# A change to a kernel

A Trainium2 kernel in Tile for eight cores. Each change is traced through the code before it is run; then its result is given, and at the end why.

## The inputs

From the reference program:

~~~python
kernel_name = 'mk_decoder_postln_d1_seqx_r8_ff77a2'
~~~

The reference program's inputs, by name, type and shape, before any split over the cores:

~~~text
x: bfloat16 [128, 64, 128]
ctx_1024: bfloat16 [128, 64, 128]
L0_attn_W_in: bfloat16 [384, 128]
L0_attn_W_out: bfloat16 [128, 128]
L0_attn_ln_g: bfloat16 [128]
L0_attn_ln_b: bfloat16 [128]
L0_xattn_ln1_g: bfloat16 [128]
L0_xattn_ln1_b: bfloat16 [128]
L0_xattn_ln2_g: bfloat16 [128]
L0_xattn_ln2_b: bfloat16 [128]
L0_xattn_Wq: bfloat16 [128, 1024]
L0_xattn_Wkv: bfloat16 [128, 2048]
L0_xattn_Wo: bfloat16 [1024, 128]
L0_ffn_W1: bfloat16 [8, 128, 512]
L0_ffn_b1: bfloat16 [8, 512]
L0_ffn_W2: bfloat16 [8, 512, 128]
L0_ffn_b2: bfloat16 [8, 128]
L0_ffn_Wg: bfloat16 [128, 8]
L0_ffn_bg: bfloat16 [8]
~~~

## The kernel

This version passes the check below.

~~~python
import numpy as np
import ml_dtypes
from concourse import bass, mybir
FP = mybir.dt.float32
BF = mybir.dt.bfloat16
AF = mybir.ActivationFunctionType
ALU = mybir.AluOpType
AX = mybir.AxisListType
LAG = 5
EARLY = 3
M1 = -1.0
NT = 8
EPS = 1e-5
SAFE = float(2.0 ** 64)
V_ON_DVE = (1, 3)
SPLIT = ((1, 6), (1, 7))
BLOCKS = [(0, 4), (4, 4)]
def input_shard_spec():
    ax = ("core_a", "core_b", "hbm")
    return {"x": (ax, None, None), "ctx_1024": (ax, None, None)}
def kernel(tc, ins, outs):
    with tc.nc.allow_low_precision(reason="bf16 matmul operands"):
        _body(tc, ins, outs)
def _tables():
    inv = 1.0 / 10000.0 ** (np.arange(0, 64, 2, dtype=np.float32) / 64)
    fr = np.arange(64, dtype=np.float32)[:, None] * inv[None, :]
    fr = np.repeat(fr, 2, axis=-1)
    sg = np.tile(np.array([-1.0, 1.0], np.float32), 32)
    cs = np.concatenate([np.cos(fr), np.sin(fr) * sg], axis=1)
    cs = np.concatenate([cs, cs], axis=0)
    blk = np.kron(np.eye(2), np.ones((64, 64)))
    eye = np.eye(128)
    return np.concatenate([eye, 2 * eye, blk, cs], axis=1).astype(ml_dtypes.bfloat16)
def _sel():
    s = np.zeros((16, 16, 128), np.float32)
    for j in range(16):
        s[j, j, :] = 1.0
    return s.reshape(16, 2048).astype(ml_dtypes.bfloat16)
def _body(tc, ins, outs):
    nc = tc.nc
    V, S, G, T = nc.vector, nc.scalar, nc.gpsimd, nc.tensor
    tab_d = nc.inline_tensor(_tables(), name="tab_const")
    sel_d = nc.inline_tensor(_sel(), name="sel_const")
    with (
        tc.sbuf_pool(name="const", bufs=1) as cp,
        tc.sbuf_pool(name="w2", bufs=2) as wp,
        tc.sbuf_pool(name="w3", bufs=3) as wp3,
        tc.sbuf_pool(name="w6", bufs=6) as wp6,
        tc.psum_pool(name="pb", bufs=4) as pb,
        tc.psum_pool(name="pm", bufs=4) as pm,
    ):
        whole = tc.block(schedule_with_timeline_sim=True)
        whole.__enter__()
        xv = ins["x"].rearrange("b s d -> (b s) d").rearrange("(t p) d -> p t d", p=128)
        cv = ins["ctx_1024"].rearrange("b s d -> (b s) d").rearrange("(t p) d -> p t d", p=128)
        X = cp.tile([128, NT, 128], BF, name="X")
        C = cp.tile([128, NT, 128], BF, name="C")
        tab = cp.tile([128, 512], BF, name="tab")
        win = cp.tile([128, 3, 128], BF, name="win")
        vecA = cp.tile([2, 128], BF, name="vecA")
        vecB = cp.tile([4, 128], BF, name="vecB")
        wq = cp.tile([128, 1024], BF, name="wq")
        wkv = cp.tile([128, 2048], BF, name="wkv")
        wout = cp.tile([128, 128], BF, name="wout")
        nc.sync.dma_start(out=X[:, 0:2, :], in_=xv[:, 0:2, :])
        nc.sync.dma_start(out=tab[:], in_=tab_d[:, :])
        nc.sync.dma_start(out=win[:], in_=ins["L0_attn_W_in"].rearrange("(c p) d -> p c d", p=128))
        for i, n in enumerate(["L0_attn_ln_g", "L0_attn_ln_b"]):
            nc.sync.dma_start(out=vecA[i:i + 1, :], in_=ins[n][:].unsqueeze(0))
        nc.sync.dma_start(out=C[:, 0:2, :], in_=cv[:, 0:2, :])
        nc.sync.dma_start(out=wq[:], in_=ins["L0_xattn_Wq"][:, :])
        nc.sync.dma_start(out=wkv[:, 0:1024], in_=ins["L0_xattn_Wkv"][:, 0:1024])
        nc.sync.dma_start(out=wout[:], in_=ins["L0_attn_W_out"][:, :])
        for i, n in enumerate(["L0_xattn_ln1_g", "L0_xattn_ln1_b", "L0_xattn_ln2_g", "L0_xattn_ln2_b"]):
            nc.sync.dma_start(out=vecB[i:i + 1, :], in_=ins[n][:].unsqueeze(0))
        nc.sync.dma_start(out=X[:, 2:4, :], in_=xv[:, 2:4, :])
        nc.sync.dma_start(out=C[:, 2:4, :], in_=cv[:, 2:4, :])
        nc.sync.dma_start(out=wkv[:, 1024:2048], in_=ins["L0_xattn_Wkv"][:, 1024:2048])
        nc.sync.dma_start(out=X[:, 4:8, :], in_=xv[:, 4:8, :])
        nc.sync.dma_start(out=C[:, 4:8, :], in_=cv[:, 4:8, :])
        wo = cp.tile([128, 8, 128], BF, name="wo")
        nc.sync.dma_start(out=wo[:], in_=ins["L0_xattn_Wo"].rearrange("(p c) d -> p c d", c=8))
        wg = cp.tile([128, 8], BF, name="wg")
        nc.sync.dma_start(out=wg[:], in_=ins["L0_ffn_Wg"][:, :])
        bg = cp.tile([128, 8], BF, name="bg")
        nc.sync.dma_start(out=bg[:], in_=ins["L0_ffn_bg"][:].unsqueeze(0).to_broadcast([128, 8]))
        b2 = cp.tile([128, 128], BF, name="b2")
        nc.gpsimd.memset(b2[:], 0.0)
        nc.sync.dma_start(out=b2[0:8, :], in_=ins["L0_ffn_b2"][:, :])
        gTs = {}
        for k in (0, 1, "r"):
            gTs[k] = cp.tile([128, 4, 128], BF, name=f"gT{k}")
            nc.gpsimd.memset(gTs[k][:], 0.0)
        b1r = cp.tile([8, 512], BF, name="b1r")
        nc.sync.dma_start(out=b1r[:], in_=ins["L0_ffn_b1"][:, :])
        w1 = cp.tile([128, 8, 512], BF, name="w1")
        nc.sync.dma_start(out=w1[:], in_=ins["L0_ffn_W1"].rearrange("e d f -> d e f"))
        w2 = cp.tile([128, 8, 4, 128], BF, name="w2")
        nc.sync.dma_start(out=w2[:], in_=ins["L0_ffn_W2"].rearrange("e (p c) d -> p e c d", c=4))
        sel = cp.tile([16, 16, 128], BF, name="sel")
        nc.sync.dma_start(out=sel[:].rearrange("p a b -> p (a b)"), in_=sel_d[:, :])
        idn, idn2, blk = tab[:, 0:128], tab[:, 128:256], tab[:, 256:384]
        cos, sin = tab[:, 384:448], tab[:, 448:512]
        nh = cp.tile([128, 16], FP, name="nh")
        V.memset(nh[:], -0.5)
        ones = cp.tile([128, 128], BF, name="ones")
        V.memset(ones[:], 1.0)
        NV = 8
        Vt = cp.tile([128, NV, 16, 66], BF, name="Vt")
        V.memset(Vt[:, :, :, 64:66], 1.0)
        X2T = cp.tile([128, NT * 128], BF, name="X2T")
        warm = cp.tile([128, 1], FP, name="warm")
        S.activation(warm[:], nh[:, 0:1], AF.Exp)
        def rstd(out, var, n, eps=EPS):
            ve = wp6.tile([128, 16], FP, name="ve")
            V.tensor_scalar(ve[:, 0:n], var, scalar1=eps, scalar2=None, op0=ALU.add)
            G.tensor_tensor(out, ve[:, 0:n], nh[:, 0:n], op=ALU.pow)
        col = cp.tile([128, 6], FP, name="col")
        winT = cp.tile([128, 384], BF, name="winT")
        woutT = cp.tile([128, 128], BF, name="woutT")
        KVT = cp.tile([128, 16, 128], BF, name="KVT")
        X1 = cp.tile([128, NT, 128], BF, name="X1")
        Mt = cp.tile([128, 16, 128], BF, name="Mt")
        def stats(src, n):
            mv = wp6.tile([128, 4, 2], FP, name="mv")
            for i in range(n):
                st = wp6.tile([128, 6], FP, name="st")
                V.bn_stats(st[:], src(i))
                V.bn_aggr(mv[:, i, :], st[:])
            return mv
        def lnapply(eng, out, src, mean, rs):
            eng.tensor_scalar(out, src, scalar1=mean, scalar2=rs, op0=ALU.subtract, op1=ALU.mult)
        def vec_cols(v, i0, n):
            pv = pm.tile([128, 8], BF, name="m")
            T.transpose(pv[:, 0:n], v[:], idn[0:n, 0:n])
            V.tensor_copy(col[:, i0:i0 + n], pv[:, 0:n])
        def win_prep():
            pw = pm.tile([128, 512], BF, name="m")
            for c in range(3):
                T.transpose(pw[:, c * 128:(c + 1) * 128], win[:, c, :], idn)
            V.tensor_copy(winT[:], pw[:, 0:384])
        def wout_prep():
            pw2 = pm.tile([128, 128], BF, name="m")
            T.transpose(pw2[:], wout[:], idn)
            S.copy(woutT[:], pw2[:])
        ops = []
        def us(x):
            return (x - 22.4) / 1.5
        def at(when, fn):
            ops.append((when, len(ops), fn))
        class Rec:
            pass
        def stage1(t0, n, early, plan):
            r = Rec()
            def s_x():
                r.mv = stats(lambda i: X[:, t0 + i, :], n)
                r.rs = wp.tile([128, 2], FP, name="rsx")
                rstd(r.rs[:, 0:n], r.mv[:, 0:n, 1], n)
            def s_c():
                r.mc = stats(lambda i: C[:, t0 + i, :], n)
                r.rc = wp.tile([128, 2], FP, name="rsc")
                rstd(r.rc[:, 0:n], r.mc[:, 0:n, 1], n)
            def s_zx():
                r.z = wp.tile([128, n, 128], BF, name=f"zx{n}")
                for i in range(n):
                    lnapply(V if early else G, r.z[:, i, :], X[:, t0 + i, :], r.mv[:, i, 0:1], r.rs[:, i:i + 1])
            def s_zc():
                r.zc = wp.tile([128, n, 128], BF, name=f"zc{n}")
                for i in range(n):
                    lnapply(V if early else G, r.zc[:, i, :], C[:, t0 + i, :], r.mc[:, i, 0:1], r.rc[:, i:i + 1])
            def s_xt():
                p = pm.tile([128, n, 128], BF, name="m")
                for i in range(n):
                    T.transpose(p[:, i, :], r.z[:, i, :], idn)
                r.xnT = wp.tile([128, n, 128], BF, name=f"xnT{n}")
                S.activation(r.xnT[:], p[:], AF.Identity, scale=col[:, 0:1], bias=col[:, 1:2])
                r.qkv = wp.tile([128, n, 384], BF, name=f"qkv{n}")
                r.ss = wp.tile([128, 2, n], FP, name=f"ss{n}")
                r.rn = wp.tile([128, 2, n], FP, name=f"rn{n}")
            def s_ct():
                pc = pm.tile([128, n, 128], BF, name="m")
                for i in range(n):
                    T.transpose(pc[:, i, :], r.zc[:, i, :], idn)
                S.activation(KVT[:, 2 * t0:2 * t0 + 2 * n, 0:64], pc[:].rearrange("p t (b k) -> p (t b) k", b=2), AF.Identity, scale=col[:, 2:3], bias=col[:, 3:4])
            def s_qkv(i):
                pq = pb.tile([128, 512], FP, name="b")
                T.matmul(pq[:, 0:384], lhsT=r.xnT[:, i, :], rhs=winT[:], start=True, stop=True)
                S.copy(r.qkv[:, i, :], pq[:, 0:384])
            def s_ss(i):
                for j in range(2):
                    sq = wp.tile([128, 128], BF, name="sq")
                    hv = r.qkv[:, i, j * 128:(j + 1) * 128]
                    V.tensor_tensor_reduce(out=sq[:], in0=hv, in1=hv, op0=ALU.mult, op1=ALU.add, scale=1.0, scalar=1e-6, accum_out=r.ss[:, j, i:i + 1])
            def s_rn():
                G.tensor_tensor(r.rn[:].rearrange("p j i -> p (j i)"), r.ss[:].rearrange("p j i -> p (j i)"), nh[:, 0:2 * n], op=ALU.pow)
            def s_rot():
                qk4 = r.qkv[:, :, 0:256].rearrange("p t (q r) -> p t q r", q=2)[:, :, :, 0:64]
                t2 = wp.tile([128, n, 2, 64], BF, name=f"t2{n}")
                E = V
                sn2 = sin.rearrange("p (i two) -> p i two", two=2)
                src = qk4.rearrange("p t q (i two) -> p t q i two", two=2)
                dst = t2[:].rearrange("p t q (i two) -> p t q i two", two=2)
                for o in range(2):
                    E.tensor_tensor(dst[:, :, :, :, o], src[:, :, :, :, 1 - o], sn2[:, :, o].unsqueeze(1).unsqueeze(1).to_broadcast([128, n, 2, 32]), op=ALU.mult)
                E.tensor_tensor(qk4, qk4, cos.unsqueeze(1).unsqueeze(1).to_broadcast([128, n, 2, 64]), op=ALU.mult)
                E.tensor_tensor(qk4, qk4, t2[:], op=ALU.add)
            def s_kv():
                r.kvp = wp.tile([128, n, 128], BF, name=f"kvp{n}")
                for i in range(n):
                    V.scalar_tensor_tensor(r.kvp[:, i, :], in0=r.qkv[:, i, 128:256], scalar=r.rn[:, 1, i:i + 1], in1=r.qkv[:, i, 256:384], op0=ALU.mult, op1=ALU.mult)
            def s_pa():
                r.pa = pm.tile([128, n, 128], FP, name="m")
                T.matmul(r.pa[:].rearrange("p a b -> p (a b)"), lhsT=blk, rhs=r.kvp[:].rearrange("p a b -> p (a b)"), start=True, stop=True)
                r.y = wp.tile([128, n, 128], BF, name=f"y{n}")
                for i in range(n):
                    V.scalar_tensor_tensor(r.y[:, i, :], in0=r.qkv[:, i, 0:128], scalar=r.rn[:, 0, i:i + 1], in1=r.pa[:, i, :], op0=ALU.mult, op1=ALU.mult)
            def s_yt():
                py = pm.tile([128, n, 128], BF, name="m")
                for i in range(n):
                    T.transpose(py[:, i, :], r.y[:, i, :], idn)
                r.yT = wp.tile([128, n, 128], BF, name=f"yT{n}")
                S.copy(r.yT[:], py[:])
            def s_u():
                r.pu = pm.tile([128, n, 128], FP, name="m")
                for i in range(n):
                    T.matmul(r.pu[:, i, :], lhsT=r.yT[:, i, :], rhs=woutT[:], start=True, stop=False)
                    T.matmul(r.pu[:, i, :], lhsT=idn2, rhs=X[:, t0 + i, :], start=False, stop=True)
                r.mu = stats(lambda i: r.pu[:, i, :], n)
                ve2 = wp.tile([128, 2, n], FP, name=f"ve2{n}")
                V.tensor_scalar(ve2[:, 0, :], r.mu[:, 0:n, 1], scalar1=EPS, scalar2=None, op0=ALU.add)
                V.tensor_scalar(ve2[:, 1, :], r.mu[:, 0:n, 1], scalar1=1.0 + EPS, scalar2=EPS * EPS, op0=ALU.mult, op1=ALU.add)
                r.rs2 = wp.tile([128, 2, n], FP, name=f"rs2{n}")
                r.cc = wp.tile([128, n], FP, name=f"cc{n}")
                r.ve2 = ve2
                G.tensor_tensor(r.rs2[:, 1, :], ve2[:, 1, :], nh[:, 0:n], op=ALU.pow)
            def s_zl():
                r.zl = wp.tile([128, n, 128], BF, name=f"zl{n}")
                for i in range(n):
                    lnapply(V, r.zl[:, i, :], r.pu[:, i, :], r.mu[:, i, 0:1], r.rs2[:, 1, i:i + 1])
            def s_lt():
                pl = pm.tile([128, n, 128], BF, name="m")
                for i in range(n):
                    T.transpose(pl[:, i, :], r.zl[:, i, :], idn)
                S.activation(KVT[:, 2 * t0:2 * t0 + 2 * n, 64:128], pl[:].rearrange("p t (b k) -> p (t b) k", b=2), AF.Identity, scale=col[:, 4:5], bias=col[:, 5:6])
            def s_x1():
                G.tensor_tensor(r.rs2[:, 0, :], r.ve2[:, 0, :], nh[:, 0:n], op=ALU.pow)
                G.tensor_tensor(r.cc[:], r.rs2[:, 0, :], r.rs2[:, 1, :], op=ALU.mult)
                G.tensor_tensor(r.cc[:], r.cc[:], r.ve2[:, 1, :], op=ALU.mult)
                for i in range(n):
                    G.tensor_scalar(X1[:, t0 + i, :], r.zl[:, i, :], scalar1=r.cc[:, i:i + 1], scalar2=None, op0=ALU.mult)
            fns = dict(x=s_x, c=s_c, zx=s_zx, zc=s_zc, xt=s_xt, ct=s_ct, q0=lambda: s_qkv(0), q1=lambda: s_qkv(1), s0=lambda: s_ss(0), s1=lambda: s_ss(1),
                       rn=s_rn, rot=s_rot, kv=s_kv, pa=s_pa, yt=s_yt, u=s_u, zl=s_zl, lt=s_lt, x1=s_x1)
            for (when, k) in plan:
                at(when, fns[k])
        qT = cp.tile([128, 8, 128], BF, name="qT")
        kT = cp.tile([128, 8, 128], BF, name="kT")
        def wm_t(src, dst, half):
            p = pm.tile([128, 4, 128], BF, name="m")
            for c in range(4):
                cc = 4 * half + c
                T.transpose(p[:, c, :], src[:, cc * 128:(cc + 1) * 128], idn)
            S.copy(dst[:, 4 * half:4 * half + 4, :], p[:])
        def wm_m(half):
            mv = Mt[:].rearrange("p (c two) d -> p c two d", two=2)
            pe = pb.tile([128, 4, 128], FP, name="b")
            pd = pb.tile([128, 4, 128], FP, name="b")
            for k in range(4):
                c = 4 * half + k
                T.matmul(pe[:, k, :], lhsT=qT[0:64, c, :], rhs=kT[0:64, c, :], start=True, stop=True)
                T.matmul(pd[:, k, :], lhsT=qT[64:128, c, :], rhs=kT[64:128, c, :], start=True, stop=True)
            S.copy(mv[:, 4 * half:4 * half + 4, 0, :], pe[:])
            S.copy(mv[:, 4 * half:4 * half + 4, 1, :], pd[:])
        X2 = cp.tile([128, NT, 128], BF, name="X2")
        gates = cp.tile([128, NT, 8], FP, name="gates")
        acc = cp.tile([128, NT, 128], FP, name="acc")
        tiles = {}
        rall = cp.tile([128, NT, 16], FP, name="rall")
        def a_init(t):
            st = Rec()
            st.QK = wp3.tile([128, 2, 16, 64], BF, name="QK")
            tiles[t] = st
            st.vs = t
            st.kv = KVT[:, 2 * t:2 * t + 2, :]
            st.x1, st.x2, st.x2T = X1[:, t, :], X2[:, t, :], X2T[:, t * 128:(t + 1) * 128]
        redo = Rec()
        redo.on = False
        def big(shape, dt):
            return pm.tile(shape, dt, name="m") if redo.on else pb.tile(shape, dt, name="b")
        def a_qk(t, i):
            st = tiles[t]
            lT = st.kv[:, :, 64:128]
            p = big([128, 4, 128], FP)
            for h in range(4):
                T.matmul(p[:, h, :], lhsT=Mt[:, i * 4 + h, :], rhs=lT, start=True, stop=True)
            S.copy(st.QK[:, :, i * 4:i * 4 + 4, :].rearrange("p b h q -> p h b q"), p[:].rearrange("p h (b q) -> p h b q", b=2))
        def a_v(t, i):
            b, n = i // 2, i % 2
            vs = (2 * tiles[t].vs + b) % NV
            p = big([128, 512], FP)
            T.matmul(p[:], lhsT=tiles[t].kv[:, b, :], rhs=wkv[:, 1024 + n * 512:1024 + (n + 1) * 512], start=True, stop=True)
            dst = Vt[:, vs, 8 * n:8 * n + 8, 0:64]
            src = p[:].rearrange("p (h d) -> p h d", h=8)
            if i in V_ON_DVE:
                V.tensor_copy(dst, src)
            else:
                S.copy(dst, src)
        def a_max(t, i):
            st = tiles[t]
            if i == 0:
                st.mx = wp3.tile([128, 16], FP, name="mx")
            p = big([128, 4, 128], FP)
            for b in range(2):
                for k in range(2):
                    T.matmul(p[:, b * 2 + k, :], lhsT=st.QK[:, b, 4 * i + 2 * k:4 * i + 2 * k + 2, :], rhs=st.kv[:, b, :], start=True, stop=True)
            V.reduce_max(st.mx[:, 4 * i:4 * i + 4], p[:], axis=AX.X)
        def a_maxT(t):
            st = tiles[t]
            nm = wp.tile([128, 16], BF, name="nm")
            V.tensor_scalar(nm[:], st.mx[:], scalar1=-1.0, scalar2=None, op0=ALU.mult)
            p = pm.tile([16, 128], BF, name="m")
            T.transpose(p[:], nm[:], idn)
            st.mT = wp3.tile([16, 128], BF, name="mT")
            V.tensor_copy(st.mT[:], p[:])
        def b_s(t, i, tm=False):
            st = tiles[t]
            if i == 0:
                st.PT = wp.tile([128, 4, 2, 4, 64], BF, name="PT")
                st.On = wp.tile([128, 16, 64], BF, name="On")
            p = big([128, 2, 4, 64], FP)
            for b in range(2):
                T.matmul(p[:, b], lhsT=st.kv[:, b, :], rhs=st.QK[:, b, 4 * i:4 * i + 4, :], start=True, stop=not tm)
                if tm:
                    for k in range(2):
                        T.matmul(p[:, b, 2 * k:2 * k + 2, :], lhsT=sel[:, i * 4 + b * 2 + k, :], rhs=st.mT[:], start=False, stop=(k == 1))
            S.activation(st.PT[:, i].rearrange("p b h q -> p (b h q)"), p[:].rearrange("p b h q -> p (b h q)"), AF.Exp, scale=0.125)
        def b_o(t, i0, tm=False):
            st = tiles[t]
            ps = {}
            for i in (i0, i0 + 1):
                ps[i] = pm.tile([128, 4, 66], FP, name="m")
                for h in range(4):
                    for b in range(2):
                        T.matmul(ps[i][64 * b:64 * b + 64, h, 0:65], lhsT=st.PT[:, i, b, h, :], rhs=Vt[:, (2 * st.vs + b) % NV, 4 * i + h, 0:65], start=True, stop=True)
            for i in (i0, i0 + 1):
                r = wp.tile([128, 4], FP, name="r")[:] if tm else rall[:, t, 4 * i:4 * i + 4]
                V.reciprocal(r, ps[i][:, :, 64])
                V.tensor_tensor(st.On[:, 4 * i:4 * i + 4, :], ps[i][:, :, 0:64], r.unsqueeze(2).to_broadcast([128, 4, 64]), op=ALU.mult)
        def c_piece(t, i):
            st = tiles[t]
            if i == 0:
                pt = pm.tile([128, 8, 128], BF, name="m")
                Of = st.On[:].rearrange("p h d -> p (h d)").rearrange("p (j c) -> p c j", c=8)
                for c in range(8):
                    T.transpose(pt[:, c, :], Of[:, c, :], idn)
                st.OT = wp.tile([128, 8, 128], BF, name="OT")
                V.tensor_copy(st.OT[:], pt[:])
            elif i == 1:
                st.pu = pm.tile([128, 128], FP, name="m")
                for c in range(8):
                    T.matmul(st.pu[:], lhsT=st.OT[:, c, :], rhs=wo[:, c, :], start=(c == 0), stop=False)
                T.matmul(st.pu[:], lhsT=idn, rhs=st.x1, start=False, stop=True)
                st.mv = stats(lambda _: st.pu[:], 1)
                st.rs = wp.tile([128, 1], FP, name="rso")
                rstd(st.rs[:], st.mv[:, 0, 1:2], 1)
            elif i == 2:
                lnapply(V, st.x2, st.pu[:], st.mv[:, 0, 0:1], st.rs[:])
            else:
                p2 = pm.tile([128, 128], BF, name="m")
                T.transpose(p2[:], st.x2, idn)
                V.tensor_copy(st.x2T, p2[:])
        views = {}
        for bi, (t0, nb) in enumerate(BLOCKS):
            views[bi] = (X2T[:, t0 * 128:(t0 + nb) * 128], gates[:, t0:t0 + nb, :], acc[:, t0:t0 + nb, :])
        def toks(bi, w):
            return views[bi][0].rearrange("p (j w) -> p w j", w=4)[:, w, :]
        rts = {}
        def r_logits(bi):
            nb = 4
            rt = rts[bi] = Rec()
            pg = pm.tile([128, 4, 8], FP, name="m")
            for w in range(nb):
                T.matmul(pg[:, w, :], lhsT=toks(bi, w), rhs=wg[:], start=True, stop=True)
            lg = rt.lg = wp.tile([128, 4, 8], FP, name="lg")
            V.tensor_tensor(lg[:, 0:nb, :], pg[:, 0:nb, :], bg[:].unsqueeze(1).to_broadcast([128, nb, 8]), op=ALU.add)
            m8 = rt.m8 = wp.tile([128, 4, 8], FP, name="m8")
            for w in range(nb):
                V.max(out=m8[:, w, :], in_=lg[:, w, :])
            df = wp.tile([128, 4], FP, name="df")
            V.tensor_tensor(df[:, 0:nb], m8[:, 0:nb, 0], m8[:, 0:nb, 1], op=ALU.subtract)
            th = rt.th = wp.tile([128, 4], FP, name="th")
            S.activation(th[:, 0:nb], df[:, 0:nb], AF.Tanh, scale=0.5)
        def r_gates(bi):
            nb = 4
            rt = rts[bi]
            lg, m8, th = rt.lg, rt.m8, rt.th
            g2 = wp.tile([128, 4], FP, name="g2")
            V.tensor_scalar(g2[:, 0:nb], th[:, 0:nb], scalar1=-0.5, scalar2=0.5, op0=ALU.mult, op1=ALU.add)
            eq = wp.tile([128, 4, 8], FP, name="eq")
            ge = wp.tile([128, 4, 8], FP, name="ge")
            def bc(ap):
                return ap.unsqueeze(2).to_broadcast([128, nb, 8])
            V.tensor_tensor(eq[:, 0:nb], lg[:, 0:nb], bc(m8[:, 0:nb, 0]), op=ALU.is_equal)
            V.tensor_tensor(ge[:, 0:nb], lg[:, 0:nb], bc(m8[:, 0:nb, 1]), op=ALU.is_ge)
            V.tensor_tensor(eq[:, 0:nb], eq[:, 0:nb], bc(th[:, 0:nb]), op=ALU.mult)
            V.tensor_tensor(eq[:, 0:nb], eq[:, 0:nb], bc(g2[:, 0:nb]), op=ALU.add)
            V.tensor_tensor(views[bi][1], eq[:, 0:nb], ge[:, 0:nb], op=ALU.mult)
            gb = rt.gb = wp.tile([128, 4, 8], BF, name="gb")
            V.tensor_copy(gb[:, 0:nb], views[bi][1])
        def r_gt(bi):
            nb = 4
            rt = rts[bi]
            gb = rt.gb
            pgt = pm.tile([8, 4, 128], BF, name="m")
            for w in range(nb):
                T.transpose(pgt[:, w, :], gb[:, w, :], idn)
            rt.gT = gTs[bi]
            V.tensor_copy(rt.gT[0:8], pgt[:])
        def r_acc(bi):
            nb = 4
            gT = rts[bi].gT
            pz = pm.tile([128, 4, 128], FP, name="m")
            for w in range(nb):
                T.matmul(pz[:, w, :], lhsT=gT[:, w, :], rhs=b2[:], start=True, stop=False)
                T.matmul(pz[:, w, :], lhsT=toks(bi, w), rhs=idn, start=False, stop=True)
            V.tensor_copy(views[bi][2], pz[:, 0:nb])
        hs = {}
        early = {}
        def f_early(c, again=False):
            p = early[1, 0, c] if again else pb.tile([128, 512], FP, name="b")
            early[1, 0, c] = p
            T.matmul(p[:], lhsT=w1[:, 0, :].rearrange("p (j c) -> p c j", c=4)[:, c, :], rhs=X2T[:, 512:1024], start=True, stop=True)
        def f_h(bi, e, c):
            t0, nb = BLOCKS[bi]
            n = nb * 128
            if c == 0 and (bi, e) not in hs:
                hs[bi, e] = wp3.tile([128, 4, 512], BF, name="hT")
            w1e = w1[:, e, :].rearrange("p (j c) -> p c j", c=4)
            p = early.get((bi, e, c))
            if p is None:
                p = pb.tile([128, 512], FP, name="b")
                T.matmul(p[:, 0:n], lhsT=w1e[:, c, :], rhs=X2T[:, t0 * 128:t0 * 128 + n], start=True, stop=True)
            S.activation(hs[bi, e][:, c, 0:n], p[:, 0:n], AF.Gelu, bias=b1c[:, c, e:e + 1])
        def f_half(e, c, half):
            t0, nb = BLOCKS[1]
            if (c, half) == (0, 0):
                hs[1, e] = wp3.tile([128, 4, 512], BF, name="hT")
            p = pb.tile([128, 512], FP, name="b")
            xs = X2T[:, t0 * 128:(t0 + nb) * 128].rearrange("p (j w) -> p j w", w=4)[:, :, 2 * half:2 * half + 2]
            T.matmul(p[:, 0:256], lhsT=w1[:, e, :].rearrange("p (j c) -> p c j", c=4)[:, c, :], rhs=xs, start=True, stop=True)
            S.activation(hs[1, e][:, c, 256 * half:256 * half + 256], p[:, 0:256], AF.Gelu, bias=b1c[:, c, e:e + 1])
        def f_y(bi, e, w):
            t0, nb = BLOCKS[bi]
            n = nb * 128
            py = pm.tile([128, 1, 128], FP, name="m")
            hv = hs[bi, e][:, :, 0:n].rearrange("p c (j w) -> p c w j", w=nb)
            if (bi, e) in SPLIT:
                hv = hs[bi, e][:].rearrange("p c (a j w) -> p c a w j", a=2, w=2)[:, :, w // 2]
            for c in range(4):
                T.matmul(py[:, 0, :], lhsT=hv[:, c, w % 2 if (bi, e) in SPLIT else w, :], rhs=w2[:, e, c, :], start=(c == 0), stop=(c == 3))
            t = t0 + w
            V.scalar_tensor_tensor(acc[:, t, :], in0=py[:, 0, :], scalar=gates[:, t, e:e + 1], in1=acc[:, t, :], op0=ALU.mult, op1=ALU.add)
        of = outs[0].rearrange("(r b) s d -> r (b s) d", r=8)
        fin = {}
        def f_stat(t):
            fin[t] = stats(lambda i: acc[:, t, :], 1)
        def f_norm(bi, w0, n):
            t0, nb = BLOCKS[bi]
            rs = wp3.tile([128, 4], FP, name="rsf")
            ve = wp6.tile([128, 16], FP, name="ve")
            for i in range(n):
                V.tensor_scalar(ve[:, i:i + 1], fin[t0 + w0 + i][:, 0, 1:2], scalar1=EPS, scalar2=None, op0=ALU.add)
            G.tensor_tensor(rs[:, 0:n], ve[:, 0:n], nh[:, 0:n], op=ALU.pow)
            X3 = cp.tile([128, n, 128], BF, name=f"X3_{bi}_{w0}")
            for i in range(n):
                t = t0 + w0 + i
                lnapply(V, X3[:, i, :], acc[:, t, :], fin[t][:, 0, 0:1], rs[:, i:i + 1])
            every = cp.tile([128, 8, n, 128], BF, name=f"every{bi}_{w0}")
            with tc.collective(replica_groups=[list(range(8))], shared_outs=[every[:]], sems=1) as cc:
                (recv,) = cc.sems
                inc = cc.remote_dma_broadcast_einops(every[:], X3[:], remote_sem=recv, repeat="R p t f -> S p R t f")
                cc.wait_inc(recv, inc, acquire=[every[:]])
            dst = of[:, t0 * 128:(t0 + nb) * 128, :].rearrange("r (p w) d -> p r w d", w=nb)[:, :, w0:w0 + n, :].rearrange("p r w d -> p r (w d)")
            nc.sync.dma_start(out=dst, in_=every[:].rearrange("p r w d -> p r (w d)"))
        epsc = cp.tile([128, 1], FP, name="epsc")
        V.memset(epsc[:], EPS)
        tl = Rec()
        tl.mv, tl.rs, tl.x3, tl.ev = {}, {}, {}, {}
        def t_table():
            tl.warm = cp.tile([128, 1], FP, name="warm2")
            S.activation(tl.warm[:], hs[1, 7][:, 3, 0:1], AF.Sqrt, scale=0.0, bias=epsc[:])
        def t_stat(w0):
            t0 = BLOCKS[1][0]
            tl.mv[w0] = stats(lambda i: acc[:, t0 + w0 + i, :], 2)
        def t_rs(w0):
            mv = tl.mv[w0]
            tl.rs[w0] = rs = wp.tile([128, 4], FP, name="rst")
            if w0 == 0:
                rstd(rs[:, 0:2], mv[:, 0:2, 1], 2)
                return
            sd = wp.tile([128, 2], FP, name="sd")
            S.activation(sd[:], mv[:, 0:2, 1], AF.Sqrt, bias=epsc[:])
            V.reciprocal(rs[:, 0:2], sd[:])
        def t_apply(w0):
            t0 = BLOCKS[1][0]
            mv, rs = tl.mv[w0], tl.rs[w0]
            tl.x3[w0] = X3 = cp.tile([128, 2, 128], BF, name=f"X3_t{w0}")
            lnapply(V, X3[:, 0, :], acc[:, t0 + w0, :], mv[:, 0, 0:1], rs[:, 0:1])
            lnapply(V, X3[:, 1, :], acc[:, t0 + w0 + 1, :], mv[:, 1, 0:1], rs[:, 1:2])
        def t_send():
            t0, nb = BLOCKS[1]
            ev = [cp.tile([128, 8, 2, 128], BF, name=f"every_t{w0}") for w0 in (0, 2)]
            with tc.collective(replica_groups=[list(range(8))], shared_outs=[e[:] for e in ev], sems=2) as cc:
                incs = [cc.remote_dma_broadcast_einops(ev[k][:], tl.x3[2 * k][:], remote_sem=cc.sems[k], repeat="R p t f -> S p R t f") for k in range(2)]
                for k in range(2):
                    cc.wait_inc(cc.sems[k], incs[k], acquire=[ev[k][:]])
            for k in range(2):
                dst = of[:, t0 * 128:(t0 + nb) * 128, :].rearrange("r (p w) d -> p r w d", w=nb)[:, :, 2 * k:2 * k + 2, :].rearrange("p r w d -> p r (w d)")
                nc.sync.dma_start(out=dst, in_=ev[k][:].rearrange("p r w d -> p r (w d)"))
        b1c = cp.tile([128, 4, 8], FP, name="b1c")
        def bias1():
            p = pm.tile([128, 4, 8], BF, name="m")
            b1v = b1r[:].rearrange("e (p c) -> e c p", c=4)
            for c in range(4):
                T.transpose(p[:, c, :], b1v[:, c, :], idn[0:8, 0:8])
            V.tensor_copy(b1c[:], p[:])
        flag = Rec()
        def f_flag():
            ra = rall[:].rearrange("p t h -> p (t h)")
            ex = wp.tile([128, 2], FP, name="ex")
            V.reduce_max(ex[:, 0:1], ra, axis=AX.X)
            V.tensor_reduce(ex[:, 1:2], ra, axis=AX.X, op=ALU.min)
            bad = wp.tile([128, 2], BF, name="bad")
            V.tensor_scalar(bad[:, 0:1], ex[:, 0:1], scalar1=SAFE, scalar2=None, op0=ALU.is_gt)
            V.tensor_scalar(bad[:, 1:2], ex[:, 1:2], scalar1=1.0 / SAFE, scalar2=None, op0=ALU.is_lt)
            pf = pm.tile([1, 2], FP, name="m")
            T.matmul(pf[:], lhsT=ones[:, 0:1], rhs=bad[:], start=True, stop=True)
            fl = cp.tile([1, 2], FP, name="fl")
            V.tensor_copy(fl[:], pf[:])
            flag.t = cp.tile([1, 1], mybir.dt.int32, name="fli")
            V.tensor_tensor(flag.t[:], fl[:, 0:1], fl[:, 1:2], op=ALU.add)
        def f_flag_load():
            flag.v = nc.values_load(flag.t[:], min_val=0, max_val=256)
        def f_redo(pending):
            with tc.If(flag.v != 0):
                redo.on = True
                with tc.For_i(0, NT) as j:
                    a_init(0)
                    st = tiles[0]
                    kvl = wp.tile([128, 2, 128], BF, name="kvl")
                    xl = wp.tile([128, 3, 128], BF, name="xl")
                    V.tensor_copy(kvl[:], KVT[:, bass.ds(j * 2, 2), :])
                    V.tensor_copy(xl[:, 0:1, :], X1[:, bass.ds(j, 1), :])
                    st.kv = kvl[:]
                    st.x1, st.x2, st.x2T = xl[:, 0, :], xl[:, 1, :], xl[:, 2, :]
                    for i in range(4):
                        a_qk(0, i)
                        a_v(0, i)
                        a_max(0, i)
                    a_maxT(0)
                    for i in range(4):
                        b_s(0, i, True)
                    b_o(0, 0, True)
                    b_o(0, 2, True)
                    for i in range(4):
                        c_piece(0, i)
                    V.tensor_copy(X2[:, bass.ds(j, 1), :], xl[:, 1:2, :])
                    V.tensor_copy(X2T[:, bass.ds(j * 128, 128)], xl[:, 2, :])
                with tc.For_i(0, 2) as j:
                    xt = wp.tile([128, 512], BF, name="xt")
                    gl = wp.tile([128, 4, 8], FP, name="gl")
                    al = wp.tile([128, 4, 128], FP, name="al")
                    V.tensor_copy(xt[:], X2T[:, bass.ds(j * 512, 512)])
                    views["r"] = (xt[:], gl[:], al[:])
                    for fn in (r_logits, r_gates, r_gt, r_acc):
                        fn("r")
                    V.tensor_copy(gates[:, bass.ds(j * 4, 4), :], gl[:])
                    V.tensor_copy(acc[:, bass.ds(j * 4, 4), :], al[:])
                gm = wp.tile([128, 4, 8], FP, name="gm")
                V.tensor_copy(gm[:], gates[:, 0:4, :])
                for (e, w) in pending:
                    V.memset(gm[:, w, e:e + 1], 0.0)
                h6, h7 = hs[0, 6], hs[0, 7]
                with tc.For_i(0, 8) as j:
                    w1l = wp.tile([128, 512], BF, name="w1l")
                    w2l = wp.tile([128, 4, 128], BF, name="w2l")
                    bl = wp.tile([128, 4, 1], FP, name="bl")
                    gl = wp.tile([128, 4, 1], FP, name="gl1")
                    V.tensor_copy(h6[:], h7[:])
                    V.tensor_copy(w1l[:].unsqueeze(1), w1[:, bass.ds(j, 1), :])
                    V.tensor_copy(w2l[:].unsqueeze(1), w2[:, bass.ds(j, 1), :, :])
                    V.tensor_copy(bl[:], b1c[:, :, bass.ds(j, 1)])
                    V.tensor_copy(gl[:], gm[:, :, bass.ds(j, 1)])
                    for c in range(4):
                        p = big([128, 512], FP)
                        T.matmul(p[:], lhsT=w1l[:].rearrange("p (j c) -> p c j", c=4)[:, c, :], rhs=X2T[:, 0:512], start=True, stop=True)
                        S.activation(h7[:, c, :], p[:], AF.Gelu, bias=bl[:, c, :])
                    hv = h7[:].rearrange("p c (j w) -> p c w j", w=4)
                    for w in range(4):
                        py = pm.tile([128, 1, 128], FP, name="m")
                        for c in range(4):
                            T.matmul(py[:, 0, :], lhsT=hv[:, c, w, :], rhs=w2l[:, c, :], start=(c == 0), stop=(c == 3))
                        V.scalar_tensor_tensor(acc[:, w, :], in0=py[:, 0, :], scalar=gl[:, w, :], in1=acc[:, w, :], op0=ALU.mult, op1=ALU.add)
                for c in range(EARLY):
                    f_early(c, True)
                S.activation(warm[:], nh[:, 0:1], AF.Gelu)
        ET = mybir.EngineType
        LB = 1
        at(us(11.8), win_prep)
        at(us(12.0), lambda: vec_cols(vecA, 0, 2))
        at(us(14.8), lambda: wm_t(wq, qT, 0))
        at(us(15.0), lambda: wm_t(wq, qT, 1))
        at(us(15.6), lambda: wm_t(wkv, kT, 0))
        at(us(15.9), wout_prep)
        at(us(16.0), lambda: vec_cols(vecB, 2, 4))
        at(us(16.1), lambda: wm_t(wkv, kT, 1))
        at(us(17.4), lambda: wm_m(0))
        at(us(18.2), lambda: wm_m(1))
        chain = [(11.0, "x"), (12.2, "zx"), (12.5, "xt"), (13.3, "q0"), (13.4, "c"), (14.1, "s0"), (14.5, "rn"), (14.6, "rot"), (15.3, "kv"), (15.7, "pa"),
                 (15.8, "zc"), (16.3, "yt"), (16.5, "ct"), (16.9, "u"), (18.5, "zl"), (18.9, "lt"), (26.0, "x1")]
        stage1(0, 1, True, [(us(w), k) for (w, k) in chain])
        stage1(1, 1, True, [(us(w + (0.4 if k == "x" else 0.9)), k) for (w, k) in chain])
        pair = [(0, "x"), (1.5, "zx"), (1.9, "c"), (4, "xt"), (4.2, "zc"), (5, "q0"), (6, "q1"), (6.9, "s0"), (7.4, "s1"), (7.45, "rn"), (8.2, "rot"),
                (7.3, "ct"), (9.2, "kv"), (10, "pa"), (11.1, "yt"), (12.2, "u"), (13.7, "zl"), (14.4, "lt"), (17.5, "x1")]
        stage1(2, 2, True, [(-5 + 0.65 * w, k) for (w, k) in pair])
        stage1(4, 2, False, [(-0.8 + w, k) for (w, k) in pair])
        stage1(6, 2, False, [(7.2 + w, k) for (w, k) in pair])
        for t in range(NT):
            off = dict(zip((0, 1), (-1.2, -0.6))).get(t, 0)
            at(4 * t + off - 0.01, lambda t=t: a_init(t))
            for i in range(4):
                n = 4 * t + i + off
                at(n + 0.2, lambda t=t, i=i: a_qk(t, i))
                at(n + 0.6, lambda t=t, i=i: a_v(t, i))
                m = n + 4 * LB
                at(m + 0.4, lambda t=t, i=i: b_s(t, i))
                if i % 2:
                    at(m + 2.1, lambda t=t, i=i: b_o(t, i - 1))
            m = 4 * (t + LB)
            at(m + 6.7, lambda t=t: c_piece(t, 0))
            at(m + 8.7, lambda t=t: c_piece(t, 1))
            at(m + 10.7, lambda t=t: c_piece(t, 2))
            at(m + 11.7, lambda t=t: c_piece(t, 3))
        at(20.8, bias1)
        n = 4 * (NT + LB) - 0.05
        TFLAG, TIF = n + 6, n + 32 * 0.13 * 4 - 0.002
        ffn = {}
        def at2(when, fn, tag):
            ffn[fn] = tag
            at(when, fn)
        for bi, m in ((0, 4 * (4 + LB) + 9.4), (1, n + 10.4)):
            for d, fn in ((0, r_logits), (1, r_gates), (2.2, r_gt), (3.2, r_acc)):
                at(m + d * 0.8, lambda fn=fn, bi=bi: fn(bi))
        for bi, (t0, nb) in enumerate(BLOCKS):
            dt = 0.13 * nb
            for e in range(8):
                for c in range(4):
                    if (bi, e) in SPLIT:
                        ns = n - (4 * (e - 6) + c) * dt
                        for half in range(2):
                            k = ns + (4 * half + 2 * (e - 6) + 0.5 * c) * dt
                            at(k, lambda e=e, c=c, half=half: f_half(e, c, half))
                            if c // 2 == half:
                                at(ns + (4 * half + 2 * (e - 6) + 2 + 0.5 * (c % 2) + 1) * dt + 0.01, lambda bi=bi, e=e, c=c: f_y(bi, e, c))
                    else:
                        at(n, lambda bi=bi, e=e, c=c: f_h(bi, e, c))
                    if c < nb and (bi, e) not in SPLIT:
                        at2(n + (LAG + (3 if (bi, e) == (0, 6) else 0)) * dt + 0.01, lambda bi=bi, e=e, c=c: f_y(bi, e, c), (e, c) if bi == 0 else None)
                    n += dt
            m = n + (LAG - 4) * dt
            if bi == 0:
                for w0 in range(0, nb, 2):
                    at(m + (w0 + 1) * dt + 0.015, lambda bi=bi, w0=w0: (f_stat(BLOCKS[bi][0] + w0), f_stat(BLOCKS[bi][0] + w0 + 1)))
                    at(m + (w0 + 1) * dt + 0.016, lambda bi=bi, w0=w0: f_norm(bi, w0, 2))
        at(n + 0.001, t_table)
        m = n - 4 * dt + 5 * dt
        for k, (d, fn) in enumerate(((-2, lambda: t_stat(0)), (-2, lambda: t_rs(0)), (-1.5, lambda: t_apply(0)), (2, lambda: t_stat(2)), (2, lambda: t_rs(2)), (2, lambda: t_apply(2)), (2, t_send))):
            at(m + d * dt + 0.001 * k + 0.03, fn)
        for c in range(EARLY):
            at(TIF - 0.05 + 0.01 * c, lambda c=c: f_early(c))
        at(TFLAG, f_flag)
        at(TIF - 0.2, f_flag_load)
        ops.sort(key=lambda o: (o[0], o[1]))
        pending = [ffn[fn] for (when, _, fn) in ops if when > TIF and ffn.get(fn)]
        assert all(e >= 6 for (e, w) in pending)
        at(TIF, lambda: f_redo(pending))
        ops.sort(key=lambda o: (o[0], o[1]))
        for (when, _, fn) in ops:
            if when < TIF:
                fn()
        whole.__exit__(None, None, None)
        for (when, _, fn) in ops:
            if when >= TIF:
                fn()
~~~

## The check

Each version is built for the chip and then run in the instruction-level simulator with its race detector on. The run must end, and the outputs must be finite and agree with the reference within bounds. A version can fail by a data race, a semaphore race, a deadlock, NaN or inf, wrong values, a read of memory that it has not written, or a refusal by the build. The simulator fills memory that was never written with NaN and refuses most reads of bytes that still belong to an earlier tile. Tile gives a tile its slot at its first write; tiles of one tag take their slots in the order in which the code first writes them, while other ready work may be reordered; a deadlock over slots is found when the kernel is built. The race detector takes semaphore waits and drains, with what follows from them, as order. Queue order serves between TensorE's matmuls and transposes, except in the row-tile case below; on another engine it does not order a compute instruction's write after an earlier compute instruction's read, whatever the distance. It also counts as data races, when nothing orders them, two engines on one PSUM bank and 32-partition quadrant, reads included; two matmuls from different row tiles of one tiling mode into one bank and quadrant; and two Pool instructions in which different Q7 cores both read or both write the same 16 partitions, the cores being counted from each operand's start partition. A wait on an engine's compute instruction covers its earlier compute instructions. Most reads of SBUF or PSUM bytes last written under another tensor's name are refused, padding included.

## Change 1, to the kernel above

~~~diff
--- before.py
+++ after.py
@@ -634,8 +634,8 @@
                 m = n + 4 * LB
                 at(m + 0.4, lambda t=t, i=i: b_s(t, i))
                 if i % 2:
-                    at(m + 2.1, lambda t=t, i=i: b_o(t, i - 1))
-            m = 4 * (t + LB)
+                    at(m + 2.1 - (2 if t == NT - 1 else 0), lambda t=t, i=i: b_o(t, i - 1))
+            m = 4 * (t + LB) - {NT - 2: 0, NT - 1: 3}.get(t, 0)
             at(m + 6.7, lambda t=t: c_piece(t, 0))
             at(m + 8.7, lambda t=t: c_piece(t, 1))
             at(m + 10.7, lambda t=t: c_piece(t, 2))
~~~

### Trace

1. The diff has one hunk with two edits.
 - The `b_o` time becomes `m + 2.1 - (2 if t == NT - 1 else 0)`. It moves the two `b_o` calls of t=7, which read `PT`, `Vt`, and write `On`, `rall` and tag "m" PSUM tiles.
 - The base for `c_piece` becomes `4 * (t + LB) - {NT - 2: 0, NT - 1: 3}.get(t, 0)`. It moves the four pieces of t=7 by 3 and leaves t=6 unchanged; they touch `On`, `OT`, `pu`, `X2`, `X2T` and tag "m".

2. How times become program order: `ops.sort(key=lambda o: (o[0], o[1]))`, then every `fn()` with `when < TIF` runs in that order. With `n = 4*(8+1) - 0.05 = 35.95`, `TIF = 35.95 + 16.64 - 0.002 = 52.588`, so all moved calls still run in the first loop. A smaller number therefore means that the instructions are written earlier in the program, and Tile takes its dependencies from that written order.

3. First trip, t=0: `off = -1.2`. For i=1, n = -0.2 and m = 3.8; `b_s(0,1)` is at 4.2 and `b_o(0,0)` at 5.9. The extra term is 0, so nothing changes. Middle trip, t=4: for i=1, n=17, m=21; `b_s(4,1)` at 21.4, `b_o(4,0)` at 23.1. The consumer stays 1.7 after its last producer.

4. Last trip, t=7, off=0:
 - i=0: n=28, m=32, `b_s(7,0)` at 32.4.
 - i=1: n=29, m=33, `b_s(7,1)` at 33.4, `b_o(7,0)` at 33+2.1-2 = 33.1.
 - i=2: m=34, `b_s(7,2)` at 34.4.
 - i=3: m=35, `b_s(7,3)` at 35.4, `b_o(7,2)` at 35.1.
 
 The written order becomes `b_s(7,0)`, `b_o(7,0)`, `b_s(7,1)`, `b_s(7,2)`, `b_o(7,2)`, `b_s(7,3)`.

5. Does `b_o(7,0)` need the output of `b_s(7,1)`? Its loop is `for i in (i0, i0 + 1)`, so i is 0 and 1, and each matmul takes `lhsT=st.PT[:, i, b, h, :]`. For i=1 it reads `PT[:, 1]`. The only writer of that part for this tile is `S.activation(st.PT[:, i]...)` in `b_s(7,1)`, which is written 0.3 later. The dependency tracker sees a read with no earlier write of that region, then a later write ordered behind the read. The reading matmuls thus do not wait for the exponentials.

6. Which bytes sit there? `st.PT = wp.tile([128, 4, 2, 4, 64], ...)` is taken in `b_s(7,0)` from `wp`, which has `bufs=2`. In the main schedule tag "PT" is used once per t, so eight tiles there share two slots; the tile of t=7 takes over a slot used by an earlier tile such as t=5. The write of `b_s(7,0)` covers index 0 of four, 512 of 2048 elements per partition. Index 1 still carries the earlier tile's exponentials under that tile's name. The simulator refuses such a read.

7. Could the scheduler reorder so that `b_s(7,1)` comes first? No: the later write depends on the earlier-written read of the same bytes, so reordering cannot put it ahead. The same holds for `b_o(7,2)`: it reads `PT[:, 3]` at 35.1 while `b_s(7,3)` is at 35.4. Both readings are certain on every schedule.

8. Other operands of the moved `b_o`: `Vt` of t=7 is written by `a_v(7,i)` at 28.6 to 31.6, before 33.1, so those values are present. `On` is first written by `b_o` itself, and its columns 0-7 and 8-15 are both written by 35.1.

9. Do the moved `c_piece` calls come too soon? For t=7, m = 36-... recomputed from the code: `4 * (7 + 1)` = 32, less 3 is 29. The pieces are at 35.7, 37.7, 39.7, 40.7. Piece 0 reads all of `On` at 35.7, after `b_o(7,2)` at 35.1, so it is in order.

10. Do the PSUM slots still suffice? For t=6 the pieces are at 34.7, 36.7, 38.7, 39.7. Its `pu` lives from 36.7 to 38.7 and that of t=7 from 37.7 to 39.7, so two of four "m" slots are held at once, and two remain for the short-lived tiles. No cycle shows. `OT` and `rso` have two slots each, which two overlapping tiles fit. `r_logits(1)` is at 46.35, after 40.7.

11. Weighing: the second edit closes on its numbers. The first edit places the consumer of `PT[:, 1]` and `PT[:, 3]` ahead of its producer in the program, on every schedule, with an earlier tile's bytes in the slot. A forecast of finite wrong numbers would need that read to be allowed; here the refused read comes first.

Verdict before the run: it reads memory that it has not written, or goes out of bounds (chance of passing: 3 in 100).

### Result

The version read memory that it had not written, or went out of bounds.

~~~text
concourse.bass_interp.WorkerFailure: Worker process crashed during simulation: 1 (exit code 1), 2 (exit code 1), 3 (exit code 1), 4 (exit code 1), 5 (exit code 1), 6 (exit code 1), 7 (exit code 1), 8 (exit code 1)
Worker 1 raised RuntimeError: Attempt to read data for sbuf tensor PT_1641 (id: 246) accessed memory that's potentially conflicting with
- PT_1336 (line 327, id: 223)
(The other workers' errors are in this exception's `raised`, and on stderr.)
~~~

## Trying a fix

Steps 5 and 6 found this fault. `PT_1641` is the tile of t=7 and `PT_1336` likely that of t=5, in the same slot. A repair must put each `b_o` after `m + 0.4`, yet before `c_piece(7, 0)` at 35.7; a shift of 1.6 does both.

~~~diff
--- before.py
+++ after.py
@@ -635,5 +635,5 @@
                 at(m + 0.4, lambda t=t, i=i: b_s(t, i))
                 if i % 2:
-                    at(m + 2.1 - (2 if t == NT - 1 else 0), lambda t=t, i=i: b_o(t, i - 1))
+                    at(m + 2.1 - (1.6 if t == NT - 1 else 0), lambda t=t, i=i: b_o(t, i - 1))
             m = 4 * (t + LB) - {NT - 2: 0, NT - 1: 3}.get(t, 0)
             at(m + 6.7, lambda t=t: c_piece(t, 0))
~~~

It should pass. The two `b_o` calls of t=7 land at 33.5 and 35.5, after `b_s` at 33.4 and 35.4 and before `c_piece(7, 0)` at 35.7, so `PT` and `On` are complete. The remaining risk is tag "m": `pu` of t=6 and of t=7 overlap from 37.7 to 38.7 and hold two of four slots, while `b_o`, which takes two at once, has ended by then. No cycle shows, so that weighs little. Chance of passing: 93 in 100.

The patched version passed the check.

The run confirms that the patched order builds and passes with the `c_piece` shift of 3 kept whole, including the two `pu` tiles that the written order overlaps; it was not run on a chip. The patch cures the fault: each `b_o` of t=7 is written after both producers of its `PT` parts. It gives up 0.4 of the 2 by which the change moved `b_o` forward.

## Why change 1 failed

Tile takes dependencies from written order, so a read written before its producer does not wait for it; the check refuses most reads of bytes that still belong to an earlier tile. Before the change, `m + 2.1` against `m + 0.4` put each `b_o` 1.7 behind the later of its two `b_s` calls, and that margin protected the read.

By the code a chip would be harmed: heads 4-7 and 12-15 of tile 7 would use an older tile's exponentials (not run).

The trace in hindsight. The forecast was right. Steps 4 to 6 decided it: 33.1 against 33.4, the loop over `(i0, i0 + 1)`, and two slots for tag "PT". The recount holds: 512 of 2048 elements after `b_s(7,0)`, pieces of t=7 at 35.7, 37.7, 39.7 and 40.7, and `r_logits(1)` at 46.35. The first result confirms the refused read of step 6. It does not settle step 9, since that run stopped first; but it reached the simulator, and a deadlock over slots is found at the build, so it already bears out that step 10 found no cycle. The patched version keeps those piece times and passes, which bears out both steps with `b_o(7,2)` at 35.5.

To carry over. When a consumer's sort time in a hand-ordered Tile program is pulled earlier, compare it with the time of every producer it reads, here both indices of `(i0, i0 + 1)`, because Tile takes dependencies from written order.
